# A change to a kernel

A Trainium2 kernel in raw Bass. Each change is traced through the code before it is run; then its result is given, and at the end why.

## The inputs

From the reference program:

~~~python
kernel_name = 'mk_gnn_resnorm_d4_gnn_r16_6fe312'
~~~

The reference program's inputs, by name, type and shape:

~~~text
x: float32 [6250, 128]
src: int32 [106250]
dst: int32 [106250]
edge_attr_64: float32 [106250, 64]
L0_gnn_W1: float32 [128, 128]
L0_gnn_b1: float32 [128]
L0_gnn_W2: float32 [128, 128]
L0_gnn_b2: float32 [128]
L1_gnn_W1: float32 [128, 128]
L1_gnn_b1: float32 [128]
L1_gnn_W2: float32 [128, 128]
L1_gnn_b2: float32 [128]
L1_gnn_W3: float32 [128, 128]
L1_gnn_b3: float32 [128]
L1_gnn_W4: float32 [128, 128]
L1_gnn_b4: float32 [128]
L2_gnn_Wn: float32 [128, 128]
L2_gnn_bn: float32 [128]
L2_gnn_We: float32 [64, 128]
L2_gnn_be: float32 [128]
L2_gnn_resid: float32 [1, 128]
L3_gnn_W_l0: float32 [128, 128]
L3_gnn_b_l0: float32 [128]
L3_gnn_W_r0: float32 [128, 128]
L3_gnn_W_l1: float32 [128, 128]
L3_gnn_b_l1: float32 [128]
L3_gnn_W_r1: float32 [128, 128]
~~~

## The kernel

This version passes the check below. Parts that the changes do not touch are left out, as marked.

~~~python
import concourse.bass as bass
from concourse import mybir
from contextlib import ExitStack
P = 128
def build(nc, a, out):
    fp32 = mybir.dt.float32
    i32 = mybir.dt.int32
    f16 = mybir.dt.float16
    ALU = mybir.AluOpType
    ACT = mybir.ActivationFunctionType
    AX = mybir.AxisListType.X
    ds = bass.ds
    N, D = a["x"].shape
    E, DE = a["edge_attr_64"].shape
    NB = -(-N // P)
    NP = NB * P
    NTAIL = N - (NB - 1) * P
    J = 17
    GE = P * J
    NG = -(-E // GE)
    PTAIL = (E - (NG - 1) * GE) // J
    assert PTAIL * J == E - (NG - 1) * GE
    NT = NG * J
    PADNODE = NP - 1
    QB = 7
    NQ = NB // QB
    QN = QB * P
    UN = QN // 2
    EPS = 1e-5
    FAR = 1.0e6
    NU = NP // UN
    UH = NU // 2
    SLOTS = 3 * P
    WIN = 256
    MARGIN = 64
    LAG = 2
    G0 = [next(g for g in range(NG + 1) if g == NG or (P * g - MARGIN) // UN >= s) for s in range(NU + 1)]
    G0[0] = 0
    DLO = [UN * u // P for u in range(NU)]
    CENTRE = 14
    RING = 4
    SR = 4
    Hd = nc.dram_tensor("h_rows", (NP, D), fp32).ap()
    Gd = nc.dram_tensor("sum_rows", (NP, D), fp32).ap()
    Ed = nc.dram_tensor("attr_rows", (NP, D), fp32).ap()
    dinv_d = nc.dram_tensor("dinv_vec", (NP,), fp32).ap()
    rc_d = nc.dram_tensor("rc_vec", (NP,), fp32).ap()
    cnt_d = nc.dram_tensor("cnt_vec", (NP,), fp32).ap()
    Td = nc.dram_tensor("edge_table", (NU * NB * SLOTS, 2), f16).ap()
    Ad = nc.dram_tensor("adjacency", (2, NB, P, UH * UN), f16).ap()
    PASSES = ["cnt", "attr"] + list(range(8))
    SELF = [0, 1, 2, 3, 4]
    with ExitStack() as ctx:
        def sb(name, shape, dt=fp32):
            return ctx.enter_context(nc.sbuf_tensor(name, shape, dt))
        def sem(name):
            return ctx.enter_context(nc.semaphore(name))
        XN = sb("XN", [P, NP])
        HN = sb("HN", [P, NP])
        HR = sb("HR", [P, NP])
        AGN = sb("AGN", [P, NP])
        AT = sb("AT", [P, NP])
        TB = sb("TB", [P, NP])
        RBW = sb("RBW", [P, NP + 2 * MARGIN])
        RB = RBW[:, MARGIN:MARGIN + NP]
        S5 = sb("S5", [P, UH * UN // 2])
        ST = sb("ST", [P, NB, 6])
        MV = sb("MV", [P, NB, 2])
        VE = sb("VE", [P, NB])
        SD = sb("SD", [P, NB])
        RS = sb("RS", [P, NB])
# ... lines 72 to 77 left out
        WR = AT[:, 0:6 * P].rearrange("p (k f) -> p k f", k=6)
        WT = sb("WT", [P, 6, P])
        WN = sb("WN", [P, 5, P])
        We2 = sb("We2", [P, P])
        BC = sb("BC", [P, 4])
        BR = sb("BR", [P, 7, P])
        CN = sb("CN", [P, NB])
# ... lines 85 to 89 left out
        SQ = sb("SQ", [P, NB])
# ... lines 91 to 96 left out
        HI = AGN[:, 0:NP // 2].bitcast(f16)
        LO = AGN[:, NP // 2:NP].bitcast(f16)
        MX = sb("MX", [P, NQ])
# ... lines 100 to 103 left out
        SC = sb("SC", [P, 9, 2])
        iot = sb("iot", [P, UN], f16)
        iok = sb("iok", [P, 2, NB], f16)
        Lt = sb("Lt", [P, P], f16)
        Uc = sb("Uc", [P, P], f16)
        I16 = sb("I16", [P, P], f16)
# ... lines 110 to 114 left out
        MXE = sb("MXE", [P, NG])
        NS = dstI[:, :].bitcast(fp32)
        sni = sb("sni", [P, 2, J], i32)
        nsv = sb("nsv", [P, 2, J])
        KEY, BASE, RK, CAP, PAYW, UU, SB = (HR[:, k * NT:(k + 1) * NT] for k in range(7))
        KEY16 = HR[:, 7 * NT:7 * NT + (NT + 1) // 2].bitcast(f16)[:, 0:NT]
        PAY = PAYW.bitcast(f16).rearrange("p (t c) -> p t c", c=2)
        off = [0]
        def carve(cols, shape=None, dt=f16):
            w = cols // (2 if dt == f16 else 1)
            v = TB[:, off[0]:off[0] + w]
            off[0] += w
            return v.bitcast(f16) if dt == f16 else (v.bitcast(dt) if dt != fp32 else v)
        OHK = [carve(4 * 2 * NB).rearrange("p (a c) -> p a c", a=4) for _ in range(2)]
        OHS = [carve(3 * P).rearrange("p (k c) -> p k c", k=3) for _ in range(3)]
        OHD = [[carve(UN) for _ in range(3)] for _ in range(3)]
        A16 = [[carve(UN) for _ in range(3)] for _ in range(2)]
        TAB = [carve(2 * SLOTS) for _ in range(2)]
        SLD = [carve(6 * NB, dt=fp32).rearrange("p (k n) -> p k n", n=NB) for _ in range(2)]
        S16 = [carve(3 * NB + 1)[:, 0:3 * NB].rearrange("p (k n) -> p k n", n=NB) for _ in range(2)]
        JK = [carve(2 * NB) for _ in range(4)]
        POS = [carve(4, dt=i32) for _ in range(SR)]
        PST = [carve(8).rearrange("p (a c) -> p a c", c=2) for _ in range(SR)]
        TI = HN[:, 0:NT].bitcast(i32)
        TF = HN[:, NT:2 * NT]
        TG = HN[:, 2 * NT:3 * NT]
        FILL = HN[:, 3 * NT:3 * NT + NU * NB * SLOTS // P].bitcast(f16)
        AE = [TB[:, k * J * DE:(k + 1) * J * DE] for k in range(2)]
        AHL = [HN[:, k * J * DE:(k + 1) * J * DE].bitcast(f16).rearrange("p (j f) -> p j f", j=J) for k in range(2)]
        OHW = [HN[:, (k + 1) * J * P:(k + 2) * J * P].bitcast(f16).rearrange("p (j f) -> p j f", j=J) for k in range(1)]
        OHW.append(TB[:, J * P:2 * J * P].bitcast(f16).rearrange("p (j f) -> p j f", j=J))
        PS = ctx.enter_context(nc.psum_tensor("PS", [P, 4096], fp32))
        RP = PS[:, 0:1024]
        BP = [PS[:, 512 * (2 + k):512 * (2 + k) + UN] for k in range(3)]
        AGG, CNT = PS[:, 2560:2560 + UN], PS[:, 3072:3072 + UN]
        TP = PS[:, 3584:4096].bitcast(f16)
        CH = PS[:, 3584:4096]
        WTP = PS[:, 2560:2560 + 6 * P]
        AGB = [PS[:, 512 * k:512 * k + UN] for k in range(UH)]
        X, Y, Z = PS[:, 0:1024], PS[:, 1024:2048], PS[:, 2048:3072]
        PB, PC = PS[:, 3072:3072 + P], PS[:, 3584:3584 + P]
# ... lines 156 to 194 left out
        s_oh, s_rp, s_rk = sem("key_hot"), sem("rank_counts"), sem("rank_read")
        s_pos, s_pay = sem("positions_staged"), sem("payload_staged")
        s_sct = [sem(f"edges_scattered_{r}") for r in range(SR)]
        s_tabl = [sem("table_loaded_0"), sem("table_loaded_1")]
        s_tt, s_sld = sem("table_turned"), sem("bucket_edges_ready")
        s_ohb, s_bm, s_ev8, s_spm = sem("edge_hot"), sem("block_counted"), sem("block_copied"), sem("block_used")
# ... lines 201 to 219 left out
        XU = {0: 0, 1: 7, 4: 14}
        YU = {p: 7 * p for p in range(8)}
        ZU = {4: 0, 5: 7, 6: 14}
        TU = {0: 0, 1: 7, 2: 14, 3: 21, 4: 28, 5: 35, 6: 42}
        LU = {0: 0, 4: 1, 5: 8, 7: 15}
        MEASURED = [0, 2, 3, 4, 5, 7]
        SMALL = [1, 6]
        EDGES = 8
        CU = {p: (k, (s_c1, s_c2, s_c3, s_c4)) for k, p in enumerate([0, 2, 3, 4, 5, 7])}
        CU[EDGES] = (0, (s_d1, s_d2, s_d3, s_d4))
        RES = {4: 1, 5: 2, 7: 3}
        EM = {1: (0, 17), 2: (17, 33), 3: (33, 49)}
        def agu(p):
            return 7 * p + (7 if p >= 4 else 0)
        def atu(p):
            return NU * p
        NGS = [G0[s + 1] - G0[s] for s in range(NU)]
        def scattered(s, r, it=None):
            n = 16 * sum(len(range(r, J, SR)) * NGS[x] for x in range(min(s, NU)))
            return n if it is None else n + (it - r) * (16 // SR) * NGS[s]
        def ahead(u):
            out_ = []
            for b in range(DLO[u], min(DLO[u] + 4, NB)):
                lo, hi = max(P * b, UN * u), min(P * b + P, UN * u + UN)
                if lo < hi:
                    out_.append((b, lo - P * b, lo - UN * u, hi - lo))
            return out_
        def bank(p, k):
            return (Y, Z if p < 2 else Y if p == 4 else X)[k]
        def in_turn(eng, body):
            with eng.Fori(0, NQ // 2) as i:
                for k in range(2):
                    body(2 * i + k, k)
            body(NQ - 1, 0)
        def ring(p):
            r = (TB if p == 5 else HR)[:, :].bitcast(f16)
            return [r[:, k * UH * UN:(k + 1) * UH * UN] for k in range(RING)] + [S5[:, :].bitcast(f16)]
        def iterations(eng, body):
            for r in range(SR):
                body(r, r)
            with eng.Fori(1, J // SR) as i:
                for r in range(SR):
                    body(SR * i + r, r)
            body(J - 1, 0)
        def builds(it):
            return 1 if isinstance(it, int) and it == 16 else 3
        def slots_of(it, a_):
            return 3 if isinstance(it, int) and 3 * it + a_ < 4 else 2
        def half_of(it):
            return it // 2 if isinstance(it, int) else None
        end = slice((NG - 1) * J, NT)
        block = ctx.enter_context(nc.Block())
        def tiles(eng, body):
            with eng.Fori(0, NG - 1) as g:
                with eng.Fori(0, J) as j:
                    body(g, j, g * J + j, P)
            with eng.Fori(0, J) as j:
                body(NG - 1, j, (NG - 1) * J + j, PTAIL)
        def rows(t):
            return t.rearrange("(b p) f -> p b f", p=P)
        def blk(t):
            return t[:, :].rearrange("p (b f) -> p b f", f=P)
        flags = {}
        def read_flag(eng, name):
            eng.wait_ge(s_flag, 1)
            flags[name] = eng.value_load(flag[0:1, 0:1], min_val=0, max_val=1)
        @block.sync
        def _(sp):
# ... lines 288 to 308 left out
            for s in range(NU + LAG):
                if 1 <= s <= NU:
# ... lines 311 to 313 left out
                    if u >= 2:
                        sp.wait_ge(s_tt, u - 1)
                    t = Td.rearrange("(u n r) c -> u n (r c)", u=NU, n=NB)[u]
                    for n0, sb0, n in ((0, DLO[u], NB - DLO[u]), (NB - DLO[u], 0, DLO[u])):
                        if n:
                            sp.dma_start(TAB[u % 2][n0:n0 + n, :], t[sb0:sb0 + n, :]).then_inc(s_tabl[u % 2], 16)
                u = s - LAG
                if u < 0:
                    continue
                def store(it, r):
                    b = r % 2
                    for a_ in range(builds(it)):
                        n = 3 * it + a_
                        sp.wait_ge(s_ev8, NB * u + n + 1)
                        k = (n + DLO[u]) % NB
                        sp.dma_start(Ad[u // UH][ds(k, 1) if not isinstance(k, int) else slice(k, k + 1), :,
                                                 (u % UH) * UN:(u % UH + 1) * UN].rearrange("o p c -> p (o c)"),
                                     A16[b][a_]).then_inc(s_aw[b][a_], 16)
                iterations(sp, store)
            for b in range(2):
                for a_ in range(3):
                    sp.wait_ge(s_aw[b][a_], 16 * NU * (9 if (b, a_) == (0, 0) else 8))
            read_flag(sp, "sp")
            def tables(p, h, g0):
                sp.dma_start(rows(Hd), h).then_inc(s_tab[p], 16)
                sp.dma_start(rows(Gd), g0).then_inc(s_tab[p], 16)
            flat = [P, NB, P]
            zero = zeros[:, :].unsqueeze(1).to_broadcast(flat)
            def attr_tile(g, j, t, n):
                sp.wait_ge(s_held, t + 1)
                size = GE if n == P else E - (NG - 1) * GE
                sp.dma_start(at[0:n, 0:DE], a["edge_attr_64"][ds(g * GE, size) if n == P else slice(g * GE, E), :]
                             .rearrange("(p j) f -> p j f", j=J)[:, ds(j, 1), :]).then_inc(s_attr, 16)
            def general(p):
                h = blk(XN if p in (0, 6) else HN)
                tables(p, h, h if p in SELF else zero)
                sp.wait_ge(s_sc[p], 16 * NT)
                sp.wait_ge(s_split, 7 * p + 7)
                if p == 4:
                    sp.dma_start(blk(AGN), rows(Ed)).then_inc(s_agn, 16)
                    sp.wait_ge(s_ax, agu(4))
                sp.dma_start(blk(AGN), rows(Gd)).then_inc(s_agn, 16)
                sp.wait_ge(s_agn, 16 * (p + 1 + (p >= 4)))
# ... lines 357 to 363 left out
            with sp.Else():
                sp.wait_ge(s_at, NU)
                sp.dma_start(cnt_d.rearrange("(o n) -> o n", o=1), RB[0:1, :]).then_inc(s_cv, 16)
                sp.sem_inc(s_cn, 16)
# ... lines 368 to 383 left out
            def blocks(p):
                slot = ring(p)
                for h in range(2):
                    n = 2 * (p - 1) + h
                    sp.wait_ge(s_af[RING], n + 1)
                    sp.dma_start(slot[RING], Ad[h][0]).then_inc(s_al[RING], 16)
                    with sp.Fori(0, (NB - 1) // RING) as i:
                        for m in range(RING):
                            sp.wait_ge(s_af[m], 12 * n + i + 1)
                            sp.dma_start(slot[m], Ad[h][ds(RING * i + 1 + m, 1), :, :].rearrange("o p c -> p (o c)")).then_inc(s_al[m], 16)
# ... lines 394 to 410 left out
        def _(pool):
# ... lines 412 to 439 left out
                def scatter(it, r):
                    n = 17 * s + it + 1
                    pool.wait_ge(s_pay, n)
                    pool.sem_inc(s_scrap, 1)
                    pool.wait_ge(s_pos, n)
                    pool.sem_inc(s_scrap, 1)
                    for a_ in range(NGS[s]):
                        g_.indirect_dma_start(out=Td[:, :], out_offset=bass.IndirectOffsetOnAxis(ap=POS[r][:, a_:a_ + 1], axis=0),
                                              in_=PST[r][:, a_, :], in_offset=None, bounds_check=NU * NB * SLOTS - 1,
                                              oob_is_err=False).then_inc(s_sct[r], 16)
# ... lines 450 to 481 left out
                def tile(g, j, t, n):
                    pool.wait_ge(s_stage, NT * PASSES.index(p) + t + 1)
                    pool.sem_inc(s_scrap, 1)
                    g_.indirect_dma_start(out=msg, out_offset=None, in_=Hd[:, :],
                                          in_offset=bass.IndirectOffsetOnAxis(ap=si[:, 0:1], axis=0)).then_inc(s_g[p], 16)
                    g_.indirect_dma_start(out=old, out_offset=None, in_=Gd[:, :],
                                          in_offset=bass.IndirectOffsetOnAxis(ap=di[:, 0:1], axis=0)).then_inc(s_old[p], 16)
                    pool.wait_ge(s_new, NT * PASSES.index(p) + t + 1)
                    pool.sem_inc(s_scrap, 1)
                    g_.indirect_dma_start(out=Gd[:, :], out_offset=bass.IndirectOffsetOnAxis(ap=xi[:, 0:1], axis=0),
                                          in_=new, in_offset=None, bounds_check=NP - 1,
                                          oob_is_err=False).then_inc(s_sc[p], 16)
# ... lines 494 to 496 left out
                def gather(g, k):
                    g_.tensor_copy(sni[:, k, :], srcI[:, ds(g * J, J)])
                    pool.drain()
                    for j in range(J):
                        g_.indirect_dma_start(out=nsv[:, k, j:j + 1], out_offset=None, in_=table,
                                              in_offset=bass.IndirectOffsetOnAxis(ap=sni[:, k, j:j + 1], axis=0)).then_inc(s_nsg[k], 16)
                def keep(g, k, uses):
                    pool.wait_ge(s_nsg[k], 16 * J * uses)
                    pool.sem_inc(s_scrap, 1)
                    g_.tensor_copy(NS[:, ds(g * J, J)], nsv[:, k, :]).then_inc(s_nsc, 1)
# ... lines 507 to 513 left out
            def residual_bias(k, n):
                pool.wait_ge(s_h, 7 * n)
                with pool.Fori(0, NQ) as q:
                    x = XN[:, ds(q * QN, QN)].rearrange("p (b f) -> p b f", f=P)
                    g_.tensor_tensor(x, x, BR[:, k, :].unsqueeze(1).to_broadcast([P, QB, P]), ALU.add)
                pool.drain().then_inc(s_res, 1)
            def residual_2():
                pool.wait_ge(s_h, 7 * 5)
                pool.wait_ge(s_zf, ZU[4] + 7)
                with pool.Fori(0, NQ) as q:
                    h = HR[:, ds(q * QN, QN)].rearrange("p (b f) -> p b f", f=P)
                    x = XN[:, ds(q * QN, QN)].rearrange("p (b f) -> p b f", f=P)
                    g_.tensor_tensor(h, h, BR[:, 6, :].unsqueeze(1).to_broadcast([P, QB, P]), ALU.add)
                    pool.drain()
                    g_.tensor_tensor(h, h, idg[:, ds(q * QB, QB)].unsqueeze(2).to_broadcast([P, QB, P]), ALU.mult)
                    pool.drain()
                    g_.tensor_tensor(x, x, h, ALU.add)
                pool.drain().then_inc(s_res, 1)
            def neighbour_rows():
                with pool.Fori(0, NQ) as q:
                    cols = ds(q * QN, QN)
                    pool.wait_ge(s_xfree, q + XU[4] + 2)
                    pool.sem_inc(s_scrap, 1)
                    g_.tensor_tensor(HN[:, cols].rearrange("p (b f) -> p b f", f=P), HR[:, cols].rearrange("p (b f) -> p b f", f=P),
                                     BR[:, 3, :].unsqueeze(1).to_broadcast([P, QB, P]), ALU.add).then_inc(s_row, 1)
            with pool.If(flags["pool"]):
                for p in PASSES:
# ... lines 541 to 548 left out
            with pool.Else():
# ... lines 550 to 552 left out
                def weighted(g, k, uses):
                    e3 = AE[k].rearrange("p (j f) -> p j f", j=J)
                    pool.wait_ge(s_ael[k], uses)
                    pool.sem_inc(s_scrap, 1)
                    g_.tensor_tensor(e3, e3, NS[:, ds(g * J, J)].unsqueeze(2).to_broadcast([P, J, DE]), ALU.mult).then_inc(s_aes, 1)
                at1 = [16 * ((NG + 1) // 2), 16 * (NG // 2)]
                weighted(0, 0, at1[0] + 16)
# ... lines 560 to 569 left out
        def _(dve):
            v = nc.vector
            def three(ap):
                return ap.rearrange("p (b f) -> p b f", f=P)
# ... lines 574 to 618 left out
            def low_half(p, q, source):
                cols = ds(q * QN, QN)
                dve.wait_ge(s_hi, q + 7 * p + 1)
                v.scalar_tensor_tensor(out=LO[:, cols], in0=source[:, cols], scalar=SC[:, p, 0:1], in1=HI[:, cols],
                                       op0=ALU.mult, op1=ALU.subtract).then_inc(s_split, 1)
            def split(p, source):
                dve.drain().then_inc(s_scale, 1)
                with dve.Fori(0, NQ) as q:
                    low_half(p, q, source)
            def prelude():
                dve.wait_ge(s_wt, 1)
                v.tensor_copy(WT[:, :, :].rearrange("p k f -> p (k f)"), WTP)
                dve.wait_ge(s_x, 32)
                for q in range(NQ):
                    v.tensor_reduce(MX[:, q:q + 1], XN[:, q * QN:(q + 1) * QN], axis=AX, op=ALU.max, apply_absolute_value=True)
                dve.drain()
                measure(0)
                split(0, XN)
            for s in range(NU + LAG):
# ... lines 638 to 640 left out
                def indicators(m, k_, part=None):
                    n = NB * u + m
                    ks = range(3 if isinstance(m, int) and m < 4 else 2)
                    if part is not None:
                        ks = ks[:1] if part == 0 else ks[1:]
                    if part == 1:
                        pass
                    elif isinstance(m, int) and m == 0:
                        if n:
                            dve.wait_ge(s_bm, n)
                    elif not (isinstance(n, int) and n <= 2):
                        dve.wait_ge(s_bm, n - 2)
                    if part != 1:
                        n_ = 3 if isinstance(m, int) and m < 4 else 2
                        v.tensor_tensor(OHS[k_][:, 0:n_, :], iot[:, 0:P].unsqueeze(1).to_broadcast([P, n_, P]),
                                        S16[u % 2][:, 0:n_, ds(m, 1)].to_broadcast([P, n_, P]), ALU.is_equal)
                    for k in ks:
                        last = v.tensor_scalar(OHD[k_][k], iot[:, :], SLD[u % 2][:, 2 * k + 1, ds(m, 1)], None, ALU.is_equal)
                    if part != 0:
                        last.then_inc(s_ohb, 1)
                def hot(it, b, ng):
                    v.tensor_tensor(OHK[b][:, 0:ng, :], iok[:, :, :].rearrange("p a c -> p (a c)").unsqueeze(1).to_broadcast([P, ng, 2 * NB]),
                                    KEY16.rearrange("p (g j) -> p g j", j=J)[:, G0[s]:G0[s] + ng, ds(it, 1)].to_broadcast([P, ng, 2 * NB]),
                                    ALU.is_equal).then_inc(s_oh, 1)
                def positions(it, r, ng):
                    dve.wait_ge(s_rk, G0[s] * J + (it + 1) * ng)
                    if s or not isinstance(it, int) or it >= SR:
                        dve.wait_ge(s_sct[r], scattered(s, r, it))
                        dve.sem_inc(s_scrap, 1)
                    cols = slice(G0[s], G0[s] + ng)
                    v.tensor_tensor(POS[r][:, 0:ng].unsqueeze(2),
                                    RK.rearrange("p (g j) -> p g j", j=J)[:, cols, ds(it, 1)],
                                    BASE.rearrange("p (g j) -> p g j", j=J)[:, cols, ds(it, 1)], ALU.add).then_inc(s_pos, 1)
                def step(it, r):
                    b = r % 2
                    ng = NGS[s] if s < NU else 0
                    nb = builds(it) if u >= 0 else 0
                    n0 = G0[min(s, NU)] * J + it * ng
                    for a_ in range(max(ng, nb)):
                        if nb == 3:
                            for m, part in ([[(1, None)], [(2, 0)], [(2, 1), (3, 0)], [(3, 1)]] if ng == 4 else
                                            [[(1, None)], [(2, None)], [(3, None)]])[a_]:
                                indicators(3 * it + m, m % 3, part)
                        if ng and a_ == ng - 1 and not (isinstance(it, int) and it == J - 1):
                            hot(it + 1, 1 - b, ng)
                        if a_ == 0 and ng and not (isinstance(it, int) and it == 0):
                            positions(it - 1, (r - 1) % SR, ng)
                        if a_ < ng:
                            dve.wait_ge(s_rp, n0 + a_ + 1)
                            t = ds((G0[s] + a_) * J + it, 1)
                            v.scalar_tensor_tensor(out=JK[a_].rearrange("p (a c) -> p a c", a=2), in0=iok[:, :, :], scalar=KEY[:, t],
                                                   in1=RP[:, 64 * s:64 * s + 128].rearrange("p (a c) -> p a c", a=2)[:, :, 0:NB],
                                                   op0=ALU.is_equal, op1=ALU.mult, accum_out=RK[:, t]).then_inc(s_rk, 1)
                    if ng and isinstance(it, int) and it == J - 1:
                        positions(it, r, ng)
                if u >= 0:
                    dve.wait_ge(s_sld, u + 1)
                    indicators(0, 0)
                if s < NU:
                    hot(0, 0, NGS[s])
                iterations(dve, step)
            dve.wait_ge(s_f1, 1)
            v.tensor_reduce(fl[:, 0:1], RK, axis=AX, op=ALU.max).then_inc(s_f1, 1)
            dve.wait_ge(s_f2, 1)
            v.tensor_scalar(flag[:, :], CH[:, 0:1], 0.5, None, ALU.is_gt).then_inc(s_flag, 1)
            read_flag(dve, "dve")
# ... lines 707 to 735 left out
            def general_sums(p, done, n):
                with dve.Fori(0, NQ) as q:
                    dve.wait_ge(s_ax, agu(p) + q + 1)
                    cols = ds(q * QN, QN)
                    if p in (1, 2, 3, 6, 7):
                        v.tensor_tensor(AT[:, cols], X[:, 0:QN], RB[:, cols], ALU.mult).then_inc(done, n)
                    else:
                        v.tensor_copy(AT[:, cols], X[:, 0:QN]).then_inc(done, n)
                    dve.drain().then_inc(s_axf, 1)
# ... lines 745 to 757 left out
            with dve.If(flags["dve"]):
                v.tensor_copy(blk(HN), dinv[:, :].unsqueeze(2).to_broadcast([P, NB, P])).then_inc(s_deg, 1)
                dve.sem_inc(s_held, 1)
                general("attr")
                general(0)
                general_sums(0, s_at0, 1)
            def row(k):
                return BR[:, k, :].unsqueeze(1).to_broadcast([P, QB, P])
            def of(t, q):
                return t[:, ds(q * QB, QB)].unsqueeze(2).to_broadcast([P, QB, P])
            def statistics(q, at_=None):
                dve.drain()
                for b in range(QB):
                    st = ST[:, b, :] if at_ == 0 else ST[:, ds(q * QB + b, 1), :].rearrange("p o c -> p (o c)")
                    v.bn_stats(st, HN[:, ds(q * QN + b * P, P)])
            def deviations(blocks, n):
                dve.drain()
                for b in range(blocks):
                    v.bn_aggr(MV[:, b, :], ST[:, b, :])
                dve.drain()
                v.tensor_scalar(VE[:, 0:blocks], MV[:, 0:blocks, 1], EPS, None, ALU.add).then_inc(s_var, 1)
                dve.wait_ge(s_sd, n)
                v.reciprocal(RS[:, 0:blocks], SD[:, 0:blocks])
                dve.drain()
            def normalise(q, at_=None):
                for b in range(QB):
                    cols = ds(q * QN + b * P, P)
                    m, r = (MV[:, b, 0:1], RS[:, b:b + 1]) if at_ == 0 else (MV[:, ds(q * QB + b, 1), 0], RS[:, ds(q * QB + b, 1)])
                    last = v.tensor_scalar(XN[:, cols], HN[:, cols], m, r, ALU.subtract, ALU.mult)
                return last
            def biggest(q):
                v.tensor_reduce(MX[:, ds(q, 1)], HN[:, ds(q * QN, QN)], axis=AX, op=ALU.max, apply_absolute_value=True)
# ... lines 790 to 824 left out
                    def finish(q):
                        cols = ds(q * QN, QN)
                        normalise(q)
                        dve.drain()
                        v.tensor_tensor(three(HN[:, cols]), three(XN[:, cols]), of(dinv, q), ALU.mult).then_inc(s_h, 1)
# ... lines 830 to 850 left out
            def fast_sums(p, h):
                dve.wait_ge(s_agg, 2 * (p - 1) + h + 1)
                for k in range(UH):
                    cols = slice((UH * h + k) * UN, (UH * h + k + 1) * UN)
                    if p in (1, 2, 3, 6, 7):
                        v.scalar_tensor_tensor(out=AT[:, cols], in0=AGB[k], scalar=SC[:, p, 1:2], in1=RB[:, cols],
                                               op0=ALU.mult, op1=ALU.mult).then_inc(s_at, 1)
                    else:
                        v.tensor_scalar(AT[:, cols], AGB[k], SC[:, p, 1:2], None, ALU.mult).then_inc(s_at, 1)
            def edge_measure(g0, g1):
                def group(g, k, uses):
                    dve.wait_ge(s_ael[k], 16 * uses)
                    v.tensor_reduce(MXE[:, ds(g, 1)], AE[k], axis=AX, op=ALU.max, apply_absolute_value=True).then_inc(s_aem, 1)
                pairs = (g1 - g0) // 2
                with dve.Fori(0, pairs) as i:
                    for m in range(2):
                        group(2 * i + g0 + m, (g0 + m) % 2, i + (g0 + m) // 2 + 1)
                for g in range(g0 + 2 * pairs, g1):
                    group(g, g % 2, g // 2 + 1)
            def edge_sums():
# ... lines 871 to 876 left out
                def add(g, k):
                    dve.wait_ge(s_eam, g + 2)
                    win = RBW[:, ds(P * g, WIN)]
                    v.scalar_tensor_tensor(out=win, in0=CH[:, 0:WIN], scalar=SC[:, EDGES, 1:2], in1=win,
                                           op0=ALU.mult, op1=ALU.add).then_inc(s_eae, 1)
                def group(g, k):
                    e3 = AE[k].rearrange("p (j f) -> p j f", j=J)
                    if not isinstance(g, int):
                        dve.wait_ge(s_eam, g)
                    for j in range(J):
                        v.tensor_scalar(OHW[k][:, j, :], iot[:, 0:WIN], dstF[:, ds(g * J + j, 1)], None, ALU.is_equal)
                    dve.wait_ge(s_ahi, g + 1)
                    v.scalar_tensor_tensor(out=AHL[k][:, :, DE:2 * DE], in0=e3, scalar=SC[:, EDGES, 0:1], in1=AHL[k][:, :, 0:DE],
                                           op0=ALU.mult, op1=ALU.subtract).then_inc(s_ahl, 1)
                def pairs(i0, i1):
                    with dve.Fori(i0, i1) as i:
                        for m in range(2):
                            g = 2 * i + 1 + m
                            k = (m + 1) % 2
                            group(g, k)
                            dve.drain()
                            add(g - 1, 1 - k)
                            dve.drain()
# ... lines 900 to 923 left out
        def _(act):
            c = nc.scalar
            def high(p, q, source):
                cols = ds(q * QN, QN)
                c.activation(HI[:, cols], source[:, cols], ACT.Copy, scale=SC[:, p, 0:1]).then_inc(s_hi, 1)
            def highs_of(p, source, count):
                act.wait_ge(s_scale, count)
                with act.Fori(0, NQ) as q:
                    high(p, q, source)
            act.wait_ge(s_key, 1)
            for s in range(NU + LAG):
                u = s - LAG
                if s == 1:
                    highs_of(0, XN, 1)
                def step(it, r):
                    b = r % 2
                    if s < NU:
                        if s or not isinstance(it, int) or it >= SR:
                            act.wait_ge(s_sct[r], scattered(s, r, it))
                            act.sem_inc(s_scrap, 1)
                        ng = NGS[s]
                        c.copy(PST[r][:, 0:ng, :],
                               PAY.rearrange("p (g j) c -> p g j c", j=J)[:, G0[s]:G0[s] + ng, ds(it, 1), :].rearrange("p g o c -> p g (o c)")
                               ).then_inc(s_pay, 1)
                    if u < 0:
                        return
                    for a_ in range(builds(it)):
                        n = NB * u + 3 * it + a_
                        if isinstance(it, int) and 3 * it + a_ == 0:
                            if n:
                                act.wait_ge(s_spm, n)
                        elif not isinstance(n, int) or n > 5:
                            act.wait_ge(s_spm, n - 5)
                            act.sem_inc(s_scrap, 1)
                        use = u * (9 if (b, a_) == (0, 0) else 8)
                        if isinstance(it, int):
                            if use + it // 2:
                                act.wait_ge(s_aw[b][a_], 16 * (use + it // 2))
                        else:
                            act.wait_ge(s_aw[b][a_], 8 * (it - b) + 16 * use)
                            act.sem_inc(s_scrap, 1)
                        act.wait_ge(s_bm, n + 1)
                        c.copy(A16[b][a_], BP[a_]).then_inc(s_ev8, 1)
                iterations(act, step)
                if 1 <= s <= NU:
                    w = s - 1
                    if w >= 2:
                        act.wait_ge(s_ohb, NB * (w - 1))
                    act.wait_ge(s_tt, w + 1)
                    c.copy(S16[w % 2], TP[:, 0:6 * 64].rearrange("p (k c n) -> p k c n", k=3, c=2)[:, :, 0, 0:NB])
                    c.copy(SLD[w % 2], TP[:, 0:6 * 64].rearrange("p (k n) -> p k n", n=64)[:, :, 0:NB]).then_inc(s_sld, 1)
                if u >= 0:
                    cols = slice(UN * u, UN * (u + 1))
                    act.wait_ge(s_un, u + 1)
                    c.copy(RB[:, cols], CNT)
                    c.activation(AT[:, cols], AGG, ACT.Copy, scale=SC[:, 0, 1:2]).then_inc(s_at, 1)
            read_flag(act, "act")
            act.wait_ge(s_sq, 1)
            c.activation(SQ[:, :], c1[:, :], ACT.Sqrt).then_inc(s_sr, 1)
            def root(n, blocks):
                act.wait_ge(s_var, n)
                c.activation(SD[:, 0:blocks], VE[:, 0:blocks], ACT.Sqrt).then_inc(s_sd, 1)
            def load(g, k, full=True):
                n = P if full else PTAIL
                act.dma_start(AE[k][0:n, :], a["edge_attr_64"][ds(g * GE, GE) if full else slice(g * GE, E), :]
                              .rearrange("(p j) f -> p (j f)", j=J)).then_inc(s_ael[k], 16)
            def reload(g, k, full=True):
                act.wait_ge(s_aem, g - 1)
                load(g, k, full)
            for p in range(8):
                if p == 4:
                    with act.If(flags["act"]):
                        with act.Fori(0, NQ) as q:
                            act.wait_ge(s_ax, agu(4) - 7 + q + 1)
                            c.copy(RB[:, ds(q * QN, QN)], X[:, 0:QN])
                            act.drain().then_inc(s_axf, 1)
                    with act.Else():
# ... lines 1001 to 1005 left out
                        def highs(g, k):
                            if not (isinstance(g, int) and g == 0):
                                act.wait_ge(s_eam, g)
                                act.sem_inc(s_scrap, 1)
                            act.wait_ge(s_aes, g + 1)
                            c.activation(AHL[k][:, :, 0:DE], AE[k].rearrange("p (j f) -> p j f", j=J), ACT.Copy,
                                         scale=SC[:, EDGES, 0:1]).then_inc(s_ahi, 1)
                        def refill(g, k, full=True):
                            act.wait_ge(s_ahl, g - 1)
                            load(g, k, full)
# ... lines 1016 to 1059 left out
                elif p in (4, 5, 6):
                    def turned(q):
                        act.wait_ge(s_zf, q + ZU[p] + 1)
                        c.copy(TB[:, ds(q * QN, QN)], Z[:, 0:QN])
                        act.drain().then_inc(s_tb, 1)
                        act.sem_inc(s_zfree, 1)
                        if p == 5:
                            high(6, q, XN)
                    def keep(q):
                        act.wait_ge(s_xf, q + XU[4] + 1)
                        c.copy(HR[:, ds(q * QN, QN)], X[:, 0:QN]).then_inc(s_xfree, 1)
                    if p == 4:
                        for q in range(2):
# ... lines 1073 to 1095 left out
                else:
                    with act.Fori(0, NQ) as q:
                        root(q + LU[p] + 1, QB)
                if p < 7 and p not in (0, 5):
                    highs_of(p + 1, HN, 1 + len([x for x in MEASURED if 0 < x <= p + 1]))
        @block.tensor
        def _(pe):
            t_ = nc.tensor
            def mm(out_, w, m, start=False):
                return t_.matmul(out_, w, m, start=start, stop=True, skip_group_check=True)
            pe.wait_ge(s_cst, 1)
            z16 = zeros[:, :].bitcast(f16)[:, 0:P]
            for k in range(2):
                mm(PS[:, 512 * k:512 * k + UN], z16, iot[:, :], start=True)
                mm(PS[:, 512 * k + UN:512 * k + 512], z16, iot[:, 0:512 - UN])
            for e in [s_xfree, s_yfree, s_zfree, s_axf, s_eam, s_eae] + s_af:
                pe.sem_inc(e, 1)
            def measured(p):
                n, (lane, line, one, spread) = CU[p]
                pe.wait_ge(lane, n + 1)
                t_.matmul(CH[0:1, 0:P], mx[:, 0:1], ident[:, :], start=True, stop=True).then_inc(line, 1)
                pe.wait_ge(one, n + 1)
                t_.matmul(CH[:, P:P + 1], ones[0:1, :], m1[0:1, 0:1], start=True, stop=True).then_inc(spread, 1)
            for s in range(NU + LAG):
                u = s - LAG
                if s == 1:
                    pe.wait_ge(s_w, 16 * 24)
                    for k in range(6):
                        last = t_.transpose(WTP[:, k * P:(k + 1) * P], WR[:, k, :], ident[:, :])
                    last.then_inc(s_wt, 1)
                    measured(0)
                if u == 0:
                    pe.wait_ge(s_split, NQ)
                def used(n, b, a_, first):
                    k = (n + DLO[u]) % NB
                    cols = ds(k * P, P) if not isinstance(k, int) else slice(k * P, k * P + P)
                    mm(AGG, HI[:, cols], A16[b][a_], start=first)
                    mm(AGG, LO[:, cols], A16[b][a_])
                    mm(CNT, O16[:, :], A16[b][a_], start=first).then_inc(s_spm, 1)
                def step(it, r):
                    b = r % 2
                    ng = NGS[s] if s < NU else 0
                    nb = builds(it) if u >= 0 else 0
                    both = range(2 if s + 1 < NU else 1)
                    t0 = G0[min(s, NU)] * J + it * ng
                    def count(w, a_):
                        for k in both:
                            last = mm(RP[:, 64 * (s + k):64 * (s + k) + NB], w[:, :], OHK[b][:, a_, NB * k:NB * k + NB])
                        return last
                    def rank(a_):
                        if a_ == 0:
                            pe.wait_ge(s_oh, J * s + it + 1)
                        count(Lt, a_).then_inc(s_rp, 1)
                    if ng:
                        rank(0)
                    for a_ in range(max(ng, nb)):
                        n = 3 * it + a_
                        N_ = NB * u + n
                        first = isinstance(n, int) and n == 0
                        if a_ < nb:
                            pe.wait_ge(s_ohb, N_ + 1)
                            if not (isinstance(N_, int) and N_ < 3):
                                pe.wait_ge(s_ev8, N_ if first else N_ - 2)
                            for k in range(slots_of(it, a_)):
                                last = mm(BP[a_], OHS[a_][:, k, :], OHD[a_][k], start=k == 0)
                            last.then_inc(s_bm, 1)
                        if a_ < ng:
                            pe.wait_ge(s_rk, t0 + a_ + 1)
                            count(Uc, a_)
                            if a_ + 1 < ng:
                                rank(a_ + 1)
                        if a_ < nb and not first:
                            if isinstance(n, int) and n == 1 and u:
                                pe.wait_ge(s_at, u)
                            pe.wait_ge(s_ev8, N_)
                            used(n - 1, b if a_ else 1 - b, (a_ - 1) % 3, isinstance(n, int) and n == 1)
                iterations(pe, step)
                if 1 <= s <= NU:
                    w = s - 1
                    pe.wait_ge(s_tabl[w % 2], 16 * sum(2 if DLO[x] else 1 for x in range(w % 2, w + 1, 2)))
                    if w:
                        pe.wait_ge(s_sld, w)
                    tab = TAB[w % 2].rearrange("p (r c) -> p r c", c=2)
                    for k in range(3):
                        for c in range(2):
                            q = 64 * (2 * k + c)
                            last = t_.transpose(TP[:, q:q + NB], tab[0:NB, P * k:P * (k + 1), c], I16[0:NB, 0:NB])
                    last.then_inc(s_tt, 1)
                if u >= 0:
                    pe.wait_ge(s_ev8, NB * (u + 1))
                    used(NB - 1, 0, 0, False)
                    for blk_, c0, d0, w_ in ahead(u):
                        for part in (HI, LO):
                            mm(AGG[:, d0:d0 + w_], part[:, blk_ * P:(blk_ + 1) * P], I16[:, c0:c0 + w_])
                    pe.drain().then_inc(s_un, 1)
            pe.wait_ge(s_f1, 2)
            t_.matmul(CH[:, 0:1], ones[:, :], fl[:, 0:1], start=True, stop=True).then_inc(s_f2, 1)
            read_flag(pe, "pe")
            def general(p):
                def tile(g, j, t, n):
                    m = NT * PASSES.index(p) + t + 1
                    pe.wait_ge(s_stage, m)
                    t_.matmul(PB, ones[:, :], Dg, start=True, stop=True).then_inc(s_bc, 1)
                    pe.wait_ge(s_m, m)
                    t_.matmul(PC, M, msg, start=True, stop=True).then_inc(s_cmb, 1)
                tiles(pe, tile)
            def sums(n, loaded):
                pe.wait_ge(s_agn, 16 * loaded)
                for q in range(NQ):
                    pe.wait_ge(s_axf, n + q + 1)
                    for b in range(QB):
                        last = t_.transpose(X[:, b * P:(b + 1) * P], AGN[:, ds(q * QN + b * P, P)], ident[:, :])
                    last.then_inc(s_ax, 1)
            def node_stage(p, n, q, parts):
                y = bank(p, q % 2)
                pe.wait_ge(s_yfree, n + q + (1 if q == 0 or p == 4 else 0))
                if q < 2 and p:
                    pe.wait_ge(s_at, atu(p) + UH + (4 if q == 0 else UH))
                for b in range(QB):
                    cols = slice(b * P, (b + 1) * P)
                    for k, (t, w) in enumerate(parts):
                        block_b = t[:, ds(q * QN + b * P, P)]
                        if w is None:
                            last = t_.transpose(y[:, cols], block_b, ident[:, :])
                        else:
                            last = t_.matmul(y[:, cols], block_b, w, start=k == 0, stop=k == len(parts) - 1)
                last.then_inc(s_yf, 1)
            def turn(p, q, source):
                pe.wait_ge(s_zfree, ZU[p] + q + 1)
                for b in range(QB):
                    last = t_.transpose(Z[:, b * P:(b + 1) * P], source[:, ds(q * QN + b * P, P)], ident[:, :])
                last.then_inc(s_zf, 1)
            def edge_group(g, k):
                pe.wait_ge(s_ahl, g + 1)
                if not (isinstance(g, int) and g == 0):
                    pe.wait_ge(s_eae, g + 1)
                for j in range(J):
                    last = mm(CH[:, 0:WIN], AHL[k][:, j, :], OHW[k][:, j, :], start=j == 0)
                last.then_inc(s_eam, 1)
            def fast(p):
                slot = ring(p)
                pe.wait_ge(s_tb, TU[p - 1] + 7)
                for h in range(2):
                    n = 2 * (p - 1) + h
                    def block_(k, m, use, first=False):
                        pe.wait_ge(s_al[m], 16 * use)
                        cols = ds(k * P, P) if not isinstance(k, int) else slice(k * P, k * P + P)
                        for part in (HI, LO):
                            for j in range(UH):
                                if first and part is HI and h:
                                    pe.wait_ge(s_at, atu(p) + j + 1)
                                last = mm(AGB[j], part[:, cols], slot[m][:, UN * j:UN * (j + 1)], start=first and part is HI)
                        last.then_inc(s_af[m], 1)
                    def four(i, edges=None):
                        for m in range(RING):
                            block_(RING * i + 1 + m, m, 12 * n + i + 1)
                            if edges and edges[m]:
                                edge_group(*edges[m])
                    if h == 0:
# ... lines 1255 to 1257 left out
                    def with_edges(i0, i1, g):
                        with pe.Fori(i0, i1) as i:
                            first_ = 6 * i + (g - 6 * i0)
                            four(2 * i, [None, (first_, 1), (first_ + 1, 0), (first_ + 2, 1)])
                            four(2 * i + 1, [None, (first_ + 3, 0), (first_ + 4, 1), (first_ + 5, 0)])
# ... lines 1263 to 1285 left out
            with pe.If(flags["pe"]):
                pe.wait_ge(s_at, NU)
                general("cnt")
                general("attr")
# ... lines 1290 to 1292 left out
            for p in range(8):
# ... lines 1294 to 1304 left out
                if p in (0, 1):
                    w = WT[:, 0, :] if p == 0 else WN[:, 0, :]
                    def hidden(q):
                        pe.wait_ge(s_xfree, XU[p] + q + 1)
                        if q < 4 and p:
                            pe.wait_ge(s_at, atu(p) + max(UH + 2, 2 * q + 2))
                        for h in range(2):
                            last = t_.matmul(X[:, 512 * h:512 * h + UN], w, AT[:, ds(q * QN + h * UN, UN)], start=True, stop=True)
                        last.then_inc(s_xf, 1)
                    hidden(0)
                    for q in range(NQ):
# ... lines 1316 to 1323 left out
                elif p == 4:
                    def layer_2(q):
                        pe.wait_ge(s_tb, TU[p] + q + 1)
                        pe.wait_ge(s_xfree, XU[p] + q + 1)
                        for b in range(QB):
                            last = t_.matmul(X[:, b * P:(b + 1) * P], TB[:, ds(q * QN + b * P, P)], WN[:, 4, :], start=True, stop=True)
                        last.then_inc(s_xf, 1)
                    for q in range(NQ + 3):
                        if q < NQ:
# ... lines 1333 to 1363 left out
_INS = ['x', 'src', 'dst', 'edge_attr_64', 'L0_gnn_W1', 'L0_gnn_b1', 'L0_gnn_W2', 'L0_gnn_b2', 'L1_gnn_W1', 'L1_gnn_b1',
# ... lines 1365 to 1367 left out
def kernel(**inputs):
# ... lines 1369 to 1374 left out
    for name in _INS:
        v = _np.ascontiguousarray(inputs[name])
        arrays[f"in_{name}_dram"] = v
        aps[name] = nc.dram_tensor(f"in_{name}_dram", v.shape, _mybir.dt.from_np(v.dtype), kind="ExternalInput").ap()
    out = nc.dram_tensor("out_0_dram", inputs["x"].shape, _mybir.dt.float32, kind="ExternalOutput").ap()
# ... lines 1380 to 1383 left out
~~~

## The check

Each version is built for the chip and then run in the instruction-level simulator with its race detector on. The run must end, and the outputs must be finite and agree with the reference within bounds. A version can fail by a data race, a semaphore race, a deadlock, NaN or inf, wrong values, a read of memory that it has not written, or a refusal by the build. The simulator fills memory that was never written with NaN and refuses most reads of bytes that still belong to an earlier tile. The race detector takes semaphore waits and drains, with what follows from them, as order. Queue order serves between TensorE's matmuls and transposes, except in the row-tile case below; on another engine it does not order a compute instruction's write after an earlier compute instruction's read, whatever the distance. It also counts as data races, when nothing orders them, two engines on one PSUM bank and 32-partition quadrant, reads included; two matmuls from different row tiles of one tiling mode into one bank and quadrant; and two Pool instructions in which different Q7 cores both read or both write the same 16 partitions, the cores being counted from each operand's start partition. A wait on an engine's compute instruction covers its earlier compute instructions. Most reads of SBUF or PSUM bytes last written under another tensor's name are refused, padding included.

## Change 1, to the kernel above

~~~diff
--- before.py
+++ after.py
@@ -683,7 +683,7 @@
                                 indicators(3 * it + m, m % 3, part)
                         if ng and a_ == ng - 1 and not (isinstance(it, int) and it == J - 1):
                             hot(it + 1, 1 - b, ng)
-                        if a_ == 0 and ng and not (isinstance(it, int) and it == 0):
+                        if a_ == 0 and ng and not (isinstance(it, int) and it < 2):
                             positions(it - 1, (r - 1) % SR, ng)
                         if a_ < ng:
                             dve.wait_ge(s_rp, n0 + a_ + 1)
@@ -691,7 +691,7 @@
                             v.scalar_tensor_tensor(out=JK[a_].rearrange("p (a c) -> p a c", a=2), in0=iok[:, :, :], scalar=KEY[:, t],
                                                    in1=RP[:, 64 * s:64 * s + 128].rearrange("p (a c) -> p a c", a=2)[:, :, 0:NB],
                                                    op0=ALU.is_equal, op1=ALU.mult, accum_out=RK[:, t]).then_inc(s_rk, 1)
-                    if ng and isinstance(it, int) and it == J - 1:
+                    if ng and isinstance(it, int) and it in (0, J - 1):
                         positions(it, r, ng)
                 if u >= 0:
                     dve.wait_ge(s_sld, u + 1)
@@ -937,6 +937,13 @@
                     highs_of(0, XN, 1)
                 def step(it, r):
                     b = r % 2
+                    if 1 <= s <= NU and isinstance(it, int) and it == J - 1:
+                        w = s - 1
+                        if w >= 2:
+                            act.wait_ge(s_ohb, NB * (w - 1))
+                        act.wait_ge(s_tt, w + 1)
+                        c.copy(S16[w % 2], TP[:, 0:6 * 64].rearrange("p (k c n) -> p k c n", k=3, c=2)[:, :, 0, 0:NB])
+                        c.copy(SLD[w % 2], TP[:, 0:6 * 64].rearrange("p (k n) -> p k n", n=64)[:, :, 0:NB]).then_inc(s_sld, 1)
                     if s < NU:
                         if s or not isinstance(it, int) or it >= SR:
                             act.wait_ge(s_sct[r], scattered(s, r, it))
@@ -965,13 +972,6 @@
                         act.wait_ge(s_bm, n + 1)
                         c.copy(A16[b][a_], BP[a_]).then_inc(s_ev8, 1)
                 iterations(act, step)
-                if 1 <= s <= NU:
-                    w = s - 1
-                    if w >= 2:
-                        act.wait_ge(s_ohb, NB * (w - 1))
-                    act.wait_ge(s_tt, w + 1)
-                    c.copy(S16[w % 2], TP[:, 0:6 * 64].rearrange("p (k c n) -> p k c n", k=3, c=2)[:, :, 0, 0:NB])
-                    c.copy(SLD[w % 2], TP[:, 0:6 * 64].rearrange("p (k n) -> p k n", n=64)[:, :, 0:NB]).then_inc(s_sld, 1)
                 if u >= 0:
                     cols = slice(UN * u, UN * (u + 1))
                     act.wait_ge(s_un, u + 1)
@@ -1136,6 +1136,17 @@
                     b = r % 2
                     ng = NGS[s] if s < NU else 0
                     nb = builds(it) if u >= 0 else 0
+                    if 1 <= s <= NU and isinstance(it, int) and it == J - 1:
+                        w = s - 1
+                        pe.wait_ge(s_tabl[w % 2], 16 * sum(2 if DLO[x] else 1 for x in range(w % 2, w + 1, 2)))
+                        if w:
+                            pe.wait_ge(s_sld, w)
+                        tab = TAB[w % 2].rearrange("p (r c) -> p r c", c=2)
+                        for k in range(3):
+                            for c in range(2):
+                                q = 64 * (2 * k + c)
+                                last = t_.transpose(TP[:, q:q + NB], tab[0:NB, P * k:P * (k + 1), c], I16[0:NB, 0:NB])
+                        last.then_inc(s_tt, 1)
                     both = range(2 if s + 1 < NU else 1)
                     t0 = G0[min(s, NU)] * J + it * ng
                     def count(w, a_):
@@ -1170,17 +1181,6 @@
                             pe.wait_ge(s_ev8, N_)
                             used(n - 1, b if a_ else 1 - b, (a_ - 1) % 3, isinstance(n, int) and n == 1)
                 iterations(pe, step)
-                if 1 <= s <= NU:
-                    w = s - 1
-                    pe.wait_ge(s_tabl[w % 2], 16 * sum(2 if DLO[x] else 1 for x in range(w % 2, w + 1, 2)))
-                    if w:
-                        pe.wait_ge(s_sld, w)
-                    tab = TAB[w % 2].rearrange("p (r c) -> p r c", c=2)
-                    for k in range(3):
-                        for c in range(2):
-                            q = 64 * (2 * k + c)
-                            last = t_.transpose(TP[:, q:q + NB], tab[0:NB, P * k:P * (k + 1), c], I16[0:NB, 0:NB])
-                    last.then_inc(s_tt, 1)
                 if u >= 0:
                     pe.wait_ge(s_ev8, NB * (u + 1))
                     used(NB - 1, 0, 0, False)
~~~

### Trace

1. The hunks, in order.
- DVE `step`: the condition on `positions(it - 1, ...)` goes from `it == 0` to `it < 2`. It touches POS, RK, BASE, `s_pos`, `s_rk`, `s_sct`.
- DVE `step`: the closing `positions(it, r, ng)` now runs for it 0 and 16. Same buffers.
- ACT: the copies TP→S16 and TP→SLD, with the waits on `s_ohb` and `s_tt` and the increment of `s_sld`, move from after `iterations` to the head of step 16.
- PE: the transposes TAB→TP (bank 7), with the waits on `s_tabl` and `s_sld` and the increment of `s_tt`, move likewise to the head of step 16.

2. Constants. SELF and the edge groups suggest NB = 49 (the assertion itself is not needed): QB = 7, QN = 896, UN = 448. With NB = 49, NP = 6272, NU = 14, UH = 7. For s ≥ 1, G0[s] is the first g with 128g − 64 ≥ 448s, and G0[0] is set to 0, so G0 = 0, 4, 8, 11, 15, 18 and so on. NGS is then 4, 4, 3, 4, 3 for the first five stages. These values depend only on UN = 448 and NG being at least 18. (SELF shows nothing about NB; the 49 comes from `EM`, whose last range ends at 49, and from the doubled `in_turn` with its odd tail.)

3. Does `positions` still run once per it, in order? For it = 0 it runs at the end of step 0; step 1 skips it; step 2 calls `positions(1, 1)`; a loop step with r = 0 calls it − 1 with ring 3; step 16 calls 15 and then 16. `s_pos` counts 17 per stage in the same order. For it = 0 the wait is `s_rk >= G0[s] * J + ng`, met by the ng rank instructions DVE has just issued, so the same-engine read of RK has its semaphore. POS[0] from the previous stage is guarded by `dve.wait_ge(s_sct[r], scattered(s, r, it))`, whose scatters need no positions issued after the previous stage. This part is sound.

4. Can the moved transposes deadlock? PE at step 16 of stage s waits on the table load of w = s − 1. SP issues that load before its stores of stage s; the lines holding its waits on scatters are partly left out, but `scattered(s, r)` counts stages below s, and G0 is built so that bucket s − 1 is complete by then. `s_sld >= w` was raised in stage s − 1. ACT at its step 16 waits `s_tt >= w + 1`; PE reaches that after step 15, where its largest wait is `s_ev8` for block 46 of the bucket, copied by ACT in step 15. No cycle is visible in the printed lines.

5. Bank 7 and the slots. TP is columns 3584 to 4095, bank 7; RP is in banks 0 and 1, BP in 2 to 4, AGG and CNT in 5 and 6. In stage 1 `measured(0)` also used CH in bank 7, read by DVE in the prelude; PE has waited on `s_rk` of stage 1 by step 16, and those ranks follow the prelude on DVE, and a wait covers earlier instructions. S16 and SLD slot w % 2 differs from u % 2, since u = s − 2; its previous readers are covered by `act.wait_ge(s_ohb, NB * (w - 1))`. No conflict.

6. What did the old position of `s_tt` also order? DVE at the start of stage s does `dve.wait_ge(s_sld, u + 1)`, that is `s_sld >= s - 1`. Before, this increment came from ACT after a `s_tt` that PE raised behind all its steps of stage s − 1, so every count of that stage was done. Now `s_tt` is raised ahead of step 16's counts. DVE then issues `hot(0, 0, NGS[s])`, which writes OHK[0][:, 0:ng]. Step 16 of the previous stage has r = 0, b = 0, so PE's `count(Lt, a_)` and `count(Uc, a_)` there read OHK[0].

7. Which counts stay ordered otherwise? Take stage 2 into stage 3. Stage 2 has ng = 3. PE at step 16: transposes, rank(0), block 48 with `s_bm`, wait `s_rk`, count(Uc, 0), rank(1), used, wait, count(Uc, 1), rank(2) with `s_rp`, wait `s_rk`, count(Uc, 2). DVE waited for the `s_rp` of rank(2), which covers everything before it. count(Uc, 2) starts only after DVE's last rank instruction and carries no increment.

8. Does any other DVE wait cover count(Uc, 2)? After that rank instruction DVE runs `positions(15)` earlier and `positions(16)` now: its waits are `s_rk`, DVE's own, and `s_sct[0]` up to it = 12. At stage 3, u = 1: `s_sld >= 2` comes from `s_tt = 2` at the head of step 16; `indicators(0, 0)` waits `s_bm >= 49`, raised by block 48, before count(Uc, 0). Then `hot(0, 0, 4)` writes OHK[0][:, 0:4], which includes index 2. The few DVE lines left out at the stage's head presumably set u and call `prelude` at s = 1; the prelude's `s_wt` wait concerns only stage 1.

9. Earlier boundaries. Stage 0 into 1 is ordered by `dve.wait_ge(s_wt, 1)`, raised by PE after stage 0. Stage 1 into 2: the uncovered read is index 3 (ng = 4), while `hot(0, 0, 3)` writes indices 0 to 2, so no bytes overlap. The first overlap is 2 into 3, and 4 into 5 repeats it. PE's reads and DVE's write are on different engines, so queue order gives nothing; the Trainium skill's overview says engines run in parallel and synchronize only through semaphores.

10. Remaining checks. The local names `w`, `tab`, `q`, `c`, `last` in PE's `step` shadow nothing it needs later, as `count` has its own `w`; ACT does not rebind `c`. Operands are as before.

11. Weighing: steps 3 to 5 close. Step 8 is an unordered write after read on OHK[0], present on every schedule for a detector that works from order. A data race is the forecast; wrong values would be possible only if the write overtook the matmul.

Verdict before the run: it fails with a data race (chance of passing: 5 in 100).

### Result

The version failed with a data race.

~~~text
RaceCondition: Single-core race (core 0)
WRITE(TB) without proper synchronization with prior op READ(TB) which is PE instruction #1017, but this WRITE is only synchronized with PE instructions through #1016.
Prior Instruction I-27246 :  PE Matmult wait:S[rank_read]>=187 out=[dt.float32@PS_set+128:[[4096, 128], [1, 49]]] in=[dt.float16@TB_set+196:[[12544, 128], [1, 49]], dt.float16@Uc_set:[[128, 128], [1, 128]]] start_tensor_calc=False stop_tensor_calc=True tile_size=(128, 128) tile_position=(0, 0) 
Current Instruction I-8781 : DVE TensorTensor out=[dt.float16@TB_set:[[12544, 128], [1, 392]]] in=[dt.float16@iok_set:[[98, 128], [0, 4], [1, 98]], dt.float16@HR_set+11849:[[12544, 128], [17, 4], [0, 98]]] op=AluOpType.is_equal  update:S[key_hot]++1
~~~

## Trying a fix

Step 8 found this fault. `rank_read>=187` is G0[3] * 17 = 11 * 17, so the READ(TB) is stage 2's `count(Uc, 2)` on OHK[0], and the 392-column DVE write is stage 3's `hot(0, 0, 4)`. The repair needs a PE signal raised after that count.

~~~diff
--- before.py
+++ after.py
@@ -698,4 +698,6 @@
                     indicators(0, 0)
                 if s < NU:
+                    if u > 0:
+                        dve.wait_ge(s_spm, NB * u)
                     hot(0, 0, NGS[s])
                 iterations(dve, step)
~~~

At stage s, `s_spm` reaches NB * u only with `used(NB - 1, 0, 0, False)` of stage s - 1, which PE issues after its last count. That orders every `hot(0, ...)` from stage 3 on. Stage 1 keeps `s_wt`, and stage 2 writes no index still being read. PE's tail needs block 48, whose DVE work is already issued, so no cycle appears. Later `s_spm` increments follow the counted ones on PE. The risk left is another order hidden by the first message. Chance of passing: 87 in 100.

The patched version passed the check.

The run confirms that waiting for `s_spm >= NB * u` cures the race, but it was not run on a chip. It orders more than needed: `hot(0, 0, ...)` now also waits for `used(NB - 1, 0, 0, False)` and ACT's copy of that block, even from 4 groups into 3, where the slot's uncovered read and the new write share no bytes. An increment on the last `count(Uc, a_)` would be narrower. "Stage 1 keeps `s_wt`" rests on left-out stage-head lines.

## Why change 1 failed

The rule that decides, which the Trainium skill's overview states, is that different engines are ordered only by semaphores. In the passing kernel the transposes after `iterations` raised `s_tt` behind every count, and ACT then raised `s_sld`, on which DVE waits before `hot(0, ...)`. Nothing orders the failing pair on a chip either, so the hazard is real there; whether the write overtakes the matmul there was not run.

The trace in hindsight. The forecast before the run of change 1 was right. Steps 6 to 8 decided it: the lost cover of `s_tt`, the count without an increment, and `hot(0, 0, 4)` reaching index 2.

Step 2's grounds for 49 do not hold: it withdraws `SELF` itself, `EM` likely lists edge groups and `in_turn` only makes NQ odd. The count of blocks in `iterations`, 16·3 + 1, gives NB = 49, and the message's widths of 49 and rows of 12544 halves agree with it.

Steps 4, 5, 8 and 9 lean on left-out lines (scatter waits, stage head, prelude). The patched version keeps the moved transposes and `positions` and passes, which settles steps 4 and 5 for the simulator. It also keeps the two OHK slots and adds no wait before stage 3, so its pass agrees with step 9: 0 into 1 and 1 into 2 needed none. The wait it adds from stage 3 on removes the race of step 8.

To carry over. When a semaphore increment is moved earlier in an engine's stream, list the reads and writes that it used to follow. For each one that conflicts with a later access on another engine, find another wait that still covers it, or add one.
